# Fused cross-attention and MLP block in hand-synchronised Bass: split-precision float32r projections, two-pass softmax over stacked heads, and a slab-resident feed-forward

A Trainium2 kernel in raw Bass, reviewed for correctness before it was run.

## The reference

~~~python
import numpy as np
import jax
import jax.numpy as jnp
def _softmax(x, axis=-1):
    return jax.nn.softmax(x, axis=axis)
def _gelu(x):
    return jax.nn.gelu(x, approximate=True)
def _silu(x):
    return jax.nn.silu(x)
def _sigmoid(x):
    return jax.nn.sigmoid(x)
def _layernorm(x, axis=-1, eps=1e-05):
    m = jnp.mean(x, axis=axis, keepdims=True)
    v = jnp.var(x, axis=axis, keepdims=True)
    return (x - m) / jnp.sqrt(v + eps)
def _scatter_add(tgt, idx, src, axis=0):
    return tgt.at[idx].add(src)
def _segment_sum(src, seg, n):
    return jax.ops.segment_sum(src, seg, n)
kernel_name = 'mk_xattn_seq_d1_seqx_r4_95ed9b'
def setup_inputs(seed: int=0):
    np.random.seed(seed)
    _w = jnp.asarray
    def _rec_inputs():
        import jax
        import jax.numpy as jnp
        _rk = jax.random.key(seed)
        x = 7.22e-05 + 1 * jax.random.normal(jax.random.fold_in(_rk, 1), (4, 512, 512), jnp.float32)
        _lenS = 512 - jax.random.randint(jax.random.fold_in(_rk, 7), (4,), 0, max(1, 512 // 4) + 1, jnp.int32)
        _lenS2 = 512 - jax.random.randint(jax.random.fold_in(_rk, 8), (4,), 0, max(1, 512 // 4) + 1, jnp.int32)
        _ctx_2048P = jax.random.normal(jax.random.fold_in(_rk, 11), (4, 16, 512), jnp.float32)
        _ctx_2048c = jax.random.dirichlet(jax.random.fold_in(_rk, 511), 0.3 * jnp.ones((16,), jnp.float32), (4, 512))
        _ctx_2048t = jnp.einsum('bsk,bkd->bsd', _ctx_2048c, _ctx_2048P)
        _ctx_2048t = _ctx_2048t * jax.lax.rsqrt(jnp.mean(jnp.square(_ctx_2048t)) + 1e-12) * 0.953939
        ctx_2048 = 2.81802e-05 + 1.00001 * (_ctx_2048t + 0.3 * jax.random.normal(jax.random.fold_in(_rk, 611), (4, 512, 512), jnp.float32))
        _validS = jnp.arange(512)[None, :] < _lenS[:, None]
        _validS2 = jnp.arange(512)[None, :] < _lenS2[:, None]
        _causal = jnp.tril(jnp.ones((512, 512), dtype=bool))
        mask_BxS2_bf1 = jnp.ones((4, 512), dtype=bool)
        return (x, ctx_2048, mask_BxS2_bf1)
    x, ctx_2048, mask_BxS2_bf1 = _rec_inputs()
    def _L0_xattn_setup():
        import jax, jax.numpy as jnp
        import numpy as np
        D = 512
        H = 16
        HD = D // H
        INNER = 4 * D
        EPS = 1e-05
        def layer_norm(x, w, b):
            mu = jnp.mean(x, axis=-1, keepdims=True)
            var = jnp.mean(jnp.square(x - mu), axis=-1, keepdims=True)
            return (x - mu) * jax.lax.rsqrt(var + EPS) * w + b
        key = jax.random.key(seed)
        ks = jax.random.split(key, 12)
        B, LQ, LK = (4, 256, 512)
        std = 0.02
        inp = {'hidden_states': jax.random.normal(ks[0], (B, LQ, D), jnp.float32), 'encoder_hidden_states': jax.random.normal(ks[1], (B, LK, D), jnp.float32), 'encoder_attention_mask': jnp.ones((B, LK), dtype=bool), 'ln1_w': jnp.ones((D,), jnp.float32), 'ln1_b': jnp.zeros((D,), jnp.float32), 'q_w': jax.random.normal(ks[2], (D, D), jnp.float32) * std, 'q_b': jnp.zeros((D,), jnp.float32), 'k_w': jax.random.normal(ks[3], (D, D), jnp.float32) * std, 'k_b': jnp.zeros((D,), jnp.float32), 'v_w': jax.random.normal(ks[4], (D, D), jnp.float32) * std, 'v_b': jnp.zeros((D,), jnp.float32), 'cproj_w': jax.random.normal(ks[5], (D, D), jnp.float32) * std, 'cproj_b': jnp.zeros((D,), jnp.float32), 'ln2_w': jnp.ones((D,), jnp.float32), 'ln2_b': jnp.zeros((D,), jnp.float32), 'fc_w': jax.random.normal(ks[6], (D, INNER), jnp.float32) * std, 'fc_b': jnp.zeros((INNER,), jnp.float32), 'proj_w': jax.random.normal(ks[7], (INNER, D), jnp.float32) * std, 'proj_b': jnp.zeros((D,), jnp.float32)}
        return inp
    _L0_xattn_all = _L0_xattn_setup()
    _L0_xattn_in = {k: v for k, v in _L0_xattn_all.items() if k in ('ln1_w', 'ln1_b', 'q_w', 'q_b', 'k_w', 'k_b', 'v_w', 'v_b', 'cproj_w', 'cproj_b', 'ln2_w', 'ln2_b', 'fc_w', 'fc_b', 'proj_w', 'proj_b')}
    del _L0_xattn_all
    return {'x': x, 'ctx_2048': ctx_2048, 'mask_BxS2_bf1': mask_BxS2_bf1, 'L0_xattn_ln1_w': _L0_xattn_in['ln1_w'], 'L0_xattn_ln1_b': _L0_xattn_in['ln1_b'], 'L0_xattn_q_w': _L0_xattn_in['q_w'], 'L0_xattn_q_b': _L0_xattn_in['q_b'], 'L0_xattn_k_w': _L0_xattn_in['k_w'], 'L0_xattn_k_b': _L0_xattn_in['k_b'], 'L0_xattn_v_w': _L0_xattn_in['v_w'], 'L0_xattn_v_b': _L0_xattn_in['v_b'], 'L0_xattn_cproj_w': _L0_xattn_in['cproj_w'], 'L0_xattn_cproj_b': _L0_xattn_in['cproj_b'], 'L0_xattn_ln2_w': _L0_xattn_in['ln2_w'], 'L0_xattn_ln2_b': _L0_xattn_in['ln2_b'], 'L0_xattn_fc_w': _L0_xattn_in['fc_w'], 'L0_xattn_fc_b': _L0_xattn_in['fc_b'], 'L0_xattn_proj_w': _L0_xattn_in['proj_w'], 'L0_xattn_proj_b': _L0_xattn_in['proj_b']}
def reference(x, ctx_2048, mask_BxS2_bf1, L0_xattn_ln1_w, L0_xattn_ln1_b, L0_xattn_q_w, L0_xattn_q_b, L0_xattn_k_w, L0_xattn_k_b, L0_xattn_v_w, L0_xattn_v_b, L0_xattn_cproj_w, L0_xattn_cproj_b, L0_xattn_ln2_w, L0_xattn_ln2_b, L0_xattn_fc_w, L0_xattn_fc_b, L0_xattn_proj_w, L0_xattn_proj_b):
    import jax
    import jax.numpy as jnp
    def _L0_xattn_ref(hidden_states, encoder_hidden_states, encoder_attention_mask, ln1_w, ln1_b, q_w, q_b, k_w, k_b, v_w, v_b, cproj_w, cproj_b, ln2_w, ln2_b, fc_w, fc_b, proj_w, proj_b):
        import jax, jax.numpy as jnp
        import numpy as np
        D = 512
        H = 16
        HD = D // H
        INNER = 4 * D
        EPS = 1e-05
        def layer_norm(x, w, b):
            mu = jnp.mean(x, axis=-1, keepdims=True)
            var = jnp.mean(jnp.square(x - mu), axis=-1, keepdims=True)
            return (x - mu) * jax.lax.rsqrt(var + EPS) * w + b
        B, LQ, _ = hidden_states.shape
        LK = encoder_hidden_states.shape[1]
        residual = hidden_states
        x = layer_norm(hidden_states, ln1_w, ln1_b)
        q = (x @ q_w + q_b).reshape(B, LQ, H, HD).transpose(0, 2, 1, 3)
        k = (encoder_hidden_states @ k_w + k_b).reshape(B, LK, H, HD).transpose(0, 2, 1, 3)
        v = (encoder_hidden_states @ v_w + v_b).reshape(B, LK, H, HD).transpose(0, 2, 1, 3)
        scale = 1.0 / np.sqrt(HD).astype(np.float32)
        scores = jnp.einsum('bhqd,bhkd->bhqk', q, k) * scale
        mask = encoder_attention_mask[:, None, None, :]
        mask_value = jnp.finfo(scores.dtype).min
        scores = jnp.where(mask, scores, mask_value)
        attn = jax.nn.softmax(scores, axis=-1)
        out = jnp.einsum('bhqk,bhkd->bhqd', attn, v)
        out = out.transpose(0, 2, 1, 3).reshape(B, LQ, D)
        out = out @ cproj_w + cproj_b
        hidden = out + residual
        residual = hidden
        y = layer_norm(hidden, ln2_w, ln2_b)
        y = jax.nn.gelu(y @ fc_w + fc_b, approximate=True)
        y = y @ proj_w + proj_b
        return residual + y
    x = _L0_xattn_ref(x, ctx_2048, mask_BxS2_bf1, L0_xattn_ln1_w, L0_xattn_ln1_b, L0_xattn_q_w, L0_xattn_q_b, L0_xattn_k_w, L0_xattn_k_b, L0_xattn_v_w, L0_xattn_v_b, L0_xattn_cproj_w, L0_xattn_cproj_b, L0_xattn_ln2_w, L0_xattn_ln2_b, L0_xattn_fc_w, L0_xattn_fc_b, L0_xattn_proj_w, L0_xattn_proj_b)
    return x
_drawn_inputs = setup_inputs
def setup_inputs(seed=0):
    import zlib
    import numpy as np
    out = dict(_drawn_inputs(seed))
    spreads = {'L0_xattn_ln1_w': (1.0, 0.6),
     'L0_xattn_ln1_b': (0.0, 0.8),
     'L0_xattn_q_b': (0.0, 0.8),
     'L0_xattn_k_b': (0.0, 0.8),
     'L0_xattn_v_b': (0.0, 0.1),
     'L0_xattn_cproj_b': (0.0, 0.1),
     'L0_xattn_ln2_w': (1.0, 0.2),
     'L0_xattn_ln2_b': (0.0, 0.342),
     'L0_xattn_fc_b': (0.0, 0.1),
     'L0_xattn_proj_b': (0.0, 0.1)}
    factors = {'L0_xattn_q_w': 7.391, 'L0_xattn_k_w': 7.323}
    for name, (base, spread) in spreads.items():
        noise = np.random.default_rng([zlib.crc32(name.encode()), seed]).standard_normal(out[name].shape)
        drawn = base * np.exp(spread * noise) if base else spread * noise
        out[name] = jnp.asarray(drawn.astype(out[name].dtype))
    for name, factor in factors.items():
        out[name] = (out[name] * factor).astype(out[name].dtype)
    return out
~~~

## The kernel

A first version; none has passed the check yet.

The kernel computes layer norm, Q/K/V projections, 16-head cross attention, the output projection, a second layer norm and a GELU MLP for four batches in one program. Each fp32 operand of a projection is split into a float32r high and low part, and three products stand in for an fp32 matmul. Heads are handled in groups of four. A first score pass finds row maxima, and a second pass folds mask and negative maximum into the contraction as extra rows, so that one `Exp` gives the probabilities. An emission helper records every instruction with a semaphore token, and SBUF regions are reused from phase to phase to fit the whole working set on chip.

~~~python
import concourse.bass as bass
from concourse import mybir
from contextlib import ExitStack
def cross_attention_block(nc: bass.Bass, x, ctxT, mask, vecs, q_w, k_w, v_w, c_w, c_b, fc_w, pj_w, pj_b, out):
    F32 = mybir.dt.float32
    R = mybir.dt.float32r
    U8 = mybir.dt.uint8
    ALU = mybir.AluOpType
    ACT = mybir.ActivationFunctionType
    AX = mybir.AxisListType
    B, T, D, H = 4, 512, 512, 16
    SCALE = 1.0 / float(32 ** 0.5)
    EPS = 1e-5
    NS = 16
    NF = 16
    ctx = ExitStack()
    progs = {e: [] for e in ("sync", "scalar", "vector", "gpsimd", "tensor")}
    sems, counts = {}, {}
    def op(eng, sem, fn, *waits):
        if sem is not None:
            if sem not in sems:
                sems[sem] = ctx.enter_context(nc.semaphore("s_" + sem))
                counts[sem] = 0
            counts[sem] += 16 if sem.startswith("d_") else 1
        progs[eng].append((fn, [w for w in waits if w is not None], sem))
        return (sem, counts[sem]) if sem is not None else None
    def flush(name, eng):
        met = {}
        for fn, waits, sem in progs[name]:
            for s, v in waits:
                if met.get(s, 0) < v:
                    eng.wait_ge(sems[s], v)
                    met[s] = v
            ins = fn(eng)
            if sem is not None:
                ins.then_inc(sems[sem], 16 if sem.startswith("d_") else 1)
    with ctx:
        def sb(name, shape, dt):
            return ctx.enter_context(nc.sbuf_tensor(name, shape, dt))
        def phased(*kinds):
            made = []
            for n, (name, shape, dt) in enumerate(kinds):
                if n == len(kinds) - 1:
                    made.append(sb(name, shape, dt))
                else:
                    with nc.sbuf_tensor(name, shape, dt) as t:
                        made.append(t)
            return made
        BIG = sb("BIG", [128, 24576], R)
        WK, KP_, WK2 = phased(("WK", [128, 8192], R), ("Pt", [128, 8, 2, 512], F32), ("SLX", [128, 8192], R))
        RAWY, YT0 = phased(("RAWY", [128, 2, 4, 512], F32), ("YT0", [128, 2, 4, 512], R))
        with nc.sbuf_tensor("V", [128, 16, 512], F32) as V:
            pass
        YT1 = sb("YT1", [128, 2, 4, 512], R)
        HR = sb("HR", [128, 2, 2, 512], R)
        RW = sb("RW", [128, 2, 1024], F32)
        R0 = sb("R0", [128, 4, 512], F32)
        R1 = sb("R1", [128, 4, 512], F32)
        R2 = sb("R2", [128, 4, 512], F32)
        ident = sb("ident", [128, 128], F32)
        ones = sb("ones", [128, 32], F32)
        cbt = sb("cbt", [128, 512], F32)
        cols = sb("cols", [128, 28 + NF], F32)
        vec = cols[:, 0:28].rearrange("p (v k) -> p v k", k=4)
        fcb = cols[:, 28:28 + NF]
        st = sb("st", [128, 4, 6], F32)
        mv = sb("mv", [128, 2, 4, 2], F32)
        rs = sb("rs", [128, 2, 4], F32)
        ve = sb("ve", [128, 2, 4], F32)
        mh = sb("mh", [128, 4], F32)
        mx = sb("mx", [128, 2, 16], F32)
        ng = sb("ng", [128, 16], F32)
        rc = sb("rc", [128, 16], F32)
        mT = sb("mT", [16, 128], R)
        WQH, WQL = BIG[:, 0:2048], None
        WV = [BIG[:, i * 2048:(i + 1) * 2048].rearrange("p (k n) -> p k n", k=4) for i in range(2)]
        WKq = [WK[:, i * 2048:(i + 1) * 2048].rearrange("p (k n) -> p k n", k=4) for i in range(4)]
        CT = [[BIG[:, 4096 + (2 * i + s) * 2048:4096 + (2 * i + s + 1) * 2048].rearrange("p (k n) -> p k n", k=4)
               for s in range(2)] for i in range(2)]
        XT = [[BIG[:, 12288 + (2 * i + s) * 2048:12288 + (2 * i + s + 1) * 2048].rearrange("p (k n) -> p k n", k=4)
               for s in range(2)] for i in range(2)]
        QK = [BIG[:, 20480 + i * 1024:20480 + (i + 1) * 1024].rearrange("p (s n) -> p s n", s=2) for i in range(4)]
        WC = [BIG[:, 20480 + i * 2048:20480 + (i + 1) * 2048].rearrange("p (k n) -> p k n", k=4) for i in range(2)]
        STK = [[BIG[:, 4096 + (2 * i + s) * 2048:4096 + (2 * i + s + 1) * 2048].rearrange("p (j n) -> p j n", j=4)
                for s in range(2)] for i in range(3)]
        AT = [BIG[:, 16384 + s * 2048:16384 + (s + 1) * 2048].rearrange("p (g n) -> p g n", g=4) for s in range(2)]
        Pt = KP_
        YT = [YT0, YT1]
        def slab(f):
            base, off = (WK2, f * 2048) if f < 4 else (BIG, (f - 4) * 2048)
            return [base[:, off + i * 512:off + (i + 1) * 512] for i in range(4)]
        ps = [ctx.enter_context(nc.psum_tensor(f"ps{i}", [128, 2, 512], F32)) for i in range(4)]
        def bank(i):
            return ps[i // 2][:, i % 2, :]
        qs = nc.dram_tensor("qs", (NS, 2, 32, 4, 512), F32, kind="Internal").ap()
        ks = nc.dram_tensor("ks", (NS, 2, 32, 4, 512), F32, kind="Internal").ap()
        hd = nc.dram_tensor("hd", (16, 128, 512), F32, kind="Internal").ap()
        mk = nc.dram_tensor("mk", (B, 512), F32, kind="Internal").ap()
        xv = x.rearrange("b (c p) n -> b p c n", p=128)
        cv = ctxT.rearrange("b (k p) n -> b p k n", p=128)
        ov = out.rearrange("b (c p) n -> (b c) p n", p=128)
        kp = lambda w: w.rearrange("(k p) n -> p k n", p=128)
        def c_ident(e):
            return e.memset(ident[:, :], 0.0)
        t = op("gpsimd", "cst", c_ident)
        t_id = op("gpsimd", "cst", lambda e: e.affine_select(
            out=ident[:, :], in_=ident[:, :], compare_op=ALU.not_equal, fill=1.0, base=0,
            pattern=[[-1, 128]], channel_multiplier=1), t)
        t_ones = op("gpsimd", "cst", lambda e: e.memset(ones[:, :], 1.0))
        t_mh = op("gpsimd", "cst", lambda e: e.memset(mh[:, :], -0.5))
        raw = [RAWY[:, 0], RAWY[:, 1], R0[:, :, :], R1[:, :, :]]
        raw_free = [[], [], [], []]
        turn = [0]
        def load_raw(src):
            i = turn[0] % 4
            turn[0] += 1
            tok = op("sync", f"d_raw{i}", lambda e: e.dma_start(raw[i], src), *raw_free[i])
            return i, tok
        t_vec = None
        ctxs, xs = {}, {}
        r_wv = load_raw(kp(v_w))
        ctxs[0] = load_raw(cv[0])
        t_vec = op("scalar", "d_vec", lambda e: e.dma_start(cols[:, :], vecs))
        r_wk = load_raw(kp(k_w))
        xs[0] = load_raw(xv[0])
        t_cb = op("sync", "d_cb", lambda e: e.dma_start(cbt[:, :], c_b.partition_broadcast(128)))
        m8 = R2[0:4, 0, 0:128].bitcast(U8)
        mf = R2[0:4, 1, :]
        t_m8 = op("sync", "d_m8", lambda e: e.dma_start(m8, mask))
        t = op("vector", "v_mf", lambda e: e.tensor_scalar(mf, m8, 1.0, None, ALU.subtract), t_m8)
        t = op("vector", "v_mf", lambda e: e.tensor_scalar(mf, mf, 2.0 ** 127, None, ALU.mult), t)
        t_mk = op("scalar", "d_mk", lambda e: e.dma_start(mk, mf), t)
        def split_raw(r, hi, lo, he, le, *free):
            i, tok = r
            if he == "scalar":
                th = op("scalar", "a_hi", lambda e: e.activation(hi, raw[i], ACT.Copy), tok, *free)
            else:
                th = op("vector", "v_hi", lambda e: e.tensor_copy(hi, raw[i]), tok, *free)
            tl = op(le, "v_lo" if le == "vector" else "g_lo", lambda e: e.tensor_tensor(
                lo, raw[i], hi.bitcast(F32), ALU.subtract), th, tok, *free)
            raw_free[i] = [tl]
            return [th, tl]
        pm = [0]
        bank_free = {i: [] for i in range(8)}
        def mm3(outp, a, b, first=True, last=True):
            def f(e):
                for n, (u, v) in enumerate(((a[0], b[0]), (a[1], b[0]), (a[0], b[1]))):
                    ins = e.matmul(outp, u, v, start=first and n == 0, stop=last and n == 2)
                return ins
            return f
        def mm_block(outp, a_of, b_of):
            def f(e):
                for k in range(4):
                    ins = mm3(outp, a_of(k), b_of(k), first=k == 0, last=k == 3)(e)
                return ins
            return f
        ct_done, xt_done, v_done = {}, {}, {}
        ct_free, xt_free = {0: [], 1: []}, {0: [], 1: []}
        full = [R2[:, i, :] for i in range(4)]
        full_free = [[t_mk], [t_mk], [], []]
        nfull = [0]
        def norm_stats(src, slot, tag, *waits):
            for c in range(4):
                t = op("vector", "v_bn", lambda e, c=c: e.bn_stats(st[:, c, :], src[:, c, :]), *waits)
            for c in range(4):
                t2 = op("vector", "v_ag", lambda e, c=c: e.bn_aggr(mv[:, slot, c, :], st[:, c, :]), t)
            t3 = op("vector", "v_ve", lambda e: e.tensor_scalar(
                ve[:, slot, :], mv[:, slot, :, 1], EPS, None, ALU.add), t2)
            return op("gpsimd", "g_rs", lambda e: e.tensor_tensor(
                rs[:, slot, :], ve[:, slot, :], mh[:, :], ALU.pow), t3, t_mh)
        def norm_apply(src, slot, tok):
            for c in range(4):
                t = op("vector", "v_nm", lambda e, c=c: e.tensor_scalar(
                    src[:, c, :], src[:, c, :], mv[:, slot, c, 0:1], rs[:, slot, c:c + 1],
                    ALU.subtract, ALU.mult), tok)
            return t
        def turn_k(src, k, bk, *waits):
            def f(e):
                for c in range(4):
                    ins = e.transpose(bank(bk)[:, c * 128:(c + 1) * 128], src[:, c, k * 128:(k + 1) * 128], ident[:, :])
                return ins
            return op("tensor", "p_tr", f, t_id, *waits)
        def affine_split(k, bk, tt, w, b, hi, lo, fb, free):
            tf = op("vector", "v_fu", lambda e: e.tensor_scalar(
                fb, bank(bk), vec[:, w, k:k + 1], vec[:, b, k:k + 1], ALU.mult, ALU.add), tt, t_vec, *free)
            th = op("scalar", "a_xh", lambda e: e.activation(hi, fb, ACT.Copy), tf)
            tl = op("gpsimd", "g_xl", lambda e: e.tensor_tensor(lo, fb, hi.bitcast(F32), ALU.subtract), th)
            return tf, th, tl
        def xt_part(b):
            i, tok = xs[b]
            t = norm_stats(raw[i], b % 2, "x", tok)
            tn = norm_apply(raw[i], b % 2, t)
            done = []
            for k in range(4):
                tt = turn_k(raw[i], k, k, tn, *bank_free[k])
                n = nfull[0] % 4
                nfull[0] += 1
                tf, th, tl = affine_split(k, k, tt, 0, 1, XT[b % 2][0][:, k, :], XT[b % 2][1][:, k, :], full[n],
                                          full_free[n] + xt_free[b % 2])
                full_free[n] = [tl]
                bank_free[k] = [tf]
                done += [th, tl]
            raw_free[i] = [tt]
            xt_done[b] = done[-2:]
        kq_free = [[], [], [], []]
        nkq = [0]
        nbk = [0]
        sc_done = {}
        def proj_T(b, g, wt, w_done, acts, a_done, bias, scr, which):
            bk = 4 + nbk[0] % 4
            nbk[0] += 1
            tm = op("tensor", "p_pj", mm_block(
                bank(bk), lambda k: [w[:, k, g * 128:(g + 1) * 128] for w in wt],
                lambda k: [a[:, k, :] for a in acts]), *w_done, *a_done, *bank_free[bk])
            n = nkq[0] % 4
            nkq[0] += 1
            dst = QK[n]
            th = op("scalar", "a_qh", lambda e: e.activation(
                dst[:, 0, :], bank(bk), ACT.Identity, bias=vec[:, bias, g:g + 1]), tm, t_vec, *kq_free[n])
            tl = op("vector", "v_ql", lambda e: e.scalar_tensor_tensor(
                out=dst[:, 1, :], in0=bank(bk), scalar=vec[:, bias, g:g + 1], in1=dst[:, 0, :].bitcast(F32),
                op0=ALU.add, op1=ALU.subtract), th, t_vec)
            bank_free[bk] = [tl]
            for h, tok in ((0, th), (1, tl)):
                td = op("sync", f"d_qk{n}", lambda e, h=h: e.dma_start(
                    scr[4 * b + g, h].rearrange("d j t -> j d t"), dst[:, h, :].bitcast(F32)), tok)
            kq_free[n] = [td]
            sc_done[(which, 4 * b + g)] = td
            return tm
        def proj_V(b, c):
            bk = 4 + nbk[0] % 4
            nbk[0] += 1
            tm = op("tensor", "p_pj", mm_block(
                bank(bk), lambda k: [a[:, k, c * 128:(c + 1) * 128] for a in CT[b % 2]],
                lambda k: [w[:, k, :] for w in WV]), *wv_done, *ct_done[b], *bank_free[bk])
            tv = op("scalar", "a_v", lambda e: e.activation(V[:, 4 * b + c, :], bank(bk), ACT.Copy), tm)
            bank_free[bk] = [tv]
            v_done[b] = tv
            return tm
        wv_done = split_raw(r_wv, WV[0], WV[1], "vector", "vector")
        ct_done[0] = split_raw(ctxs[0], CT[0][0], CT[0][1], "scalar", "gpsimd")
        r_wq = load_raw(kp(q_w))
        wk_done = split_raw(r_wk, WKq[0], WKq[1], "scalar", "gpsimd")
        ctxs[1] = load_raw(cv[1])
        xt_part(0)
        wq_done = split_raw(r_wq, WKq[2], WKq[3], "scalar", "gpsimd")
        xs[1] = load_raw(xv[1])
        for b in range(B):
            for c in range(4):
                tm = proj_V(b, c)
            for g in range(4):
                tm = proj_T(b, g, WKq[0:2], wk_done, CT[b % 2], ct_done[b], 3, ks, "k")
            ct_free[b % 2] = [tm]
            if b + 1 < B:
                ct_done[b + 1] = split_raw(ctxs[b + 1], CT[(b + 1) % 2][0], CT[(b + 1) % 2][1], "scalar", "gpsimd",
                                           *ct_free[(b + 1) % 2])
                if b + 2 < B:
                    ctxs[b + 2] = load_raw(cv[b + 2])
                xt_part(b + 1)
                if b + 2 < B:
                    xs[b + 2] = load_raw(xv[b + 2])
            for g in range(4):
                tm = proj_T(b, g, WKq[2:4], wq_done, XT[b % 2], xt_done[b], 2, qs, "q")
            xt_free[b % 2] = [tm]
        t_p0 = tm
        stk_free = {0: [ct_free[0][0]], 1: [ct_free[1][0]], 2: [xt_free[0][0]]}
        stk_done = {}
        t_row = {}
        def load_stack(s):
            n = s % 3
            Q_, K_ = STK[n]
            both = lambda scr: scr[s].rearrange("h d j t -> (h d) j t")
            if s < 3:
                t1 = op("gpsimd", "g_one", lambda e: e.memset(Q_[96:98, :, :].bitcast(F32), 1.0), *stk_free[n])
                t1 = op("gpsimd", "g_one", lambda e: e.memset(K_[96:98, :, :].bitcast(F32), 1.0), *stk_free[n])
                t_row[n] = t1
            w = [sc_done[("q", s)], sc_done[("k", s)], t_row[n], t_mk, *stk_free[n]]
            qd, kd = Q_.bitcast(F32), K_.bitcast(F32)
            for d, src in ((qd[0:64], both(qs)), (kd[32:96], both(ks)), (qd[64:96], qs[s, 0]), (kd[0:32], ks[s, 0]),
                           (kd[96:97], mk[s // 4:s // 4 + 1].rearrange("o (a t) -> o a t", a=1).broadcast_to([1, 4, 512]))):
                t = op("sync", f"d_st{n}", lambda e, d=d, src=src: e.dma_start(d, src), *w)
            stk_done[s] = t
        u_free = [list(bank_free[0]) + list(bank_free[1]), list(bank_free[2]) + list(bank_free[3]),
                  list(bank_free[4]) + list(bank_free[5])]
        nu = [0]
        mx_free = [[], []]
        mx_part = {}
        m_done = {}
        stk_p1 = {}
        def max_unit(s, n):
            hp, qc = n % 2, n // 2
            u = nu[0] % 3
            nu[0] += 1
            Q_, K_ = STK[s % 3]
            def f(e):
                for i in range(2):
                    j = 2 * hp + i
                    ins = e.matmul(ps[u][:, i, :], Q_[0:97, j, qc * 128:(qc + 1) * 128], K_[0:97, j, :],
                                   start=True, stop=True)
                return ins
            tm = op("tensor", "p_s1", f, stk_done[s], *u_free[u])
            mo = mx[:, s % 2, :].rearrange("p (j c) -> p j c", j=4)[:, 2 * hp:2 * hp + 2, qc]
            tv = op("vector", "v_mx", lambda e: e.tensor_reduce(mo, ps[u][:, :, :], AX.X, ALU.max), tm, *mx_free[s % 2])
            u_free[u] = [tv]
            mx_part[s] = tv
        mt_free = []
        def max_rows(s):
            tn = op("vector", "v_ng", lambda e: e.tensor_scalar(ng[:, :], mx[:, s % 2, :], -1.0, None, ALU.mult),
                    mx_part[s], *ng_free)
            mx_free[s % 2] = [tn]
            tp = op("tensor", "p_mt", lambda e: e.transpose(bank(7)[0:16, 0:128], ng[:, :], ident[:, :]), tn,
                    t_id, *bank_free[7])
            ng_free[:] = [tp]
            ta = op("scalar", "a_mt", lambda e: e.activation(mT[:, :], bank(7)[0:16, 0:128], ACT.Copy), tp, *mt_free)
            bank_free[7] = [ta]
            q97 = STK[s % 3][0].bitcast(F32)[97:98, :, :]
            td = op("sync", "d_m", lambda e: e.dma_start(q97, mT[:, :].bitcast(F32)), ta)
            mt_free[:] = [td]
            m_done[s] = td
        ng_free = []
        p_done, p_read = {}, {i: [] for i in range(8)}
        p_last = {}
        def exp_unit(s, kc, hp):
            u = nu[0] % 3
            nu[0] += 1
            Q_, K_ = STK[s % 3]
            def f(e):
                for i in range(2):
                    j = 2 * hp + i
                    ins = e.matmul(ps[u][:, i, :], K_[0:98, j, kc * 128:(kc + 1) * 128], Q_[0:98, j, :],
                                   start=True, stop=True)
                return ins
            tm = op("tensor", "p_s2", f, stk_done[s], m_done[s], *u_free[u])
            r = (2 * (4 * s + kc) + hp) % 8
            ta = op("scalar", "a_ex", lambda e: e.activation(Pt[:, r, :, :], ps[u][:, :, :], ACT.Exp, scale=SCALE),
                    tm, t_p0, *p_read[r])
            u_free[u] = [ta]
            p_read[r] = []
            p_done[(s, kc, hp)] = ta
            stk_free[s % 3] = [tm]
        acc_done, acc_free = {}, [[], []]
        def add_unit(s, kc, hp):
            r = (2 * (4 * s + kc) + hp) % 8
            acc = R0[:, 2 * hp:2 * hp + 2, :]
            if kc == 0:
                return
            a = Pt[:, (r - 2) % 8, :, :] if kc == 1 else acc
            w = [p_done[(s, kc, hp)], p_done[(s, kc - 1, hp)]]
            w += acc_free[hp] if kc == 1 else [acc_done[(s, hp)]]
            eng, sem = ("vector", "v_ac") if (kc, hp) == (3, 1) else ("gpsimd", "g_ac")
            t = op(eng, sem, lambda e: e.tensor_tensor(acc, a, Pt[:, r, :, :], ALU.add), *w)
            acc_done[(s, hp)] = t
            p_read[r].append(t)
            if kc == 1:
                p_read[(r - 2) % 8].append(t)
        pv_done = {}
        def pv(s, kc):
            b, g = divmod(s, 4)
            def f(e):
                for j in range(4):
                    r = (2 * (4 * s + kc) + j // 2) % 8
                    c = (4 * g + j) * 32
                    ins = e.matmul(bank(6)[32 * j:32 * j + 32, :], V[:, 4 * b + kc, c:c + 32], Pt[:, r, j % 2, :],
                                   start=kc == 0, stop=kc == 3)
                return ins
            w = list(bank_free[6]) if kc == 0 else []
            t = op("tensor", "p_pv", f, p_done[(s, kc, 0)], p_done[(s, kc, 1)], v_done[b], *w)
            for hp in range(2):
                p_read[(2 * (4 * s + kc) + hp) % 8].append(t)
            if kc == 3:
                ta = op("scalar", "a_pv", lambda e: e.activation(R1[:, 0, :], bank(6), ACT.Copy), t, *att_free)
                bank_free[6] = [ta]
                pv_done[s] = ta
        att_free = []
        at_free = []
        t1_free = []
        at_done = {}
        def finish(s):
            g = s % 4
            def f(e):
                for j in range(4):
                    ins = e.matmul(bank(7)[32 * j:32 * j + 32, :], ones[:, :], R0[:, j, :], start=True, stop=True)
                return ins
            ts = op("tensor", "p_sm", f, acc_done[(s, 0)], acc_done[(s, 1)], t_ones, *bank_free[7])
            acc_free[0], acc_free[1] = [ts], [ts]
            t = op("vector", "v_t1", lambda e: e.transpose(R1[:, 1, :], bank(7)), ts)
            bank_free[7] = [t]
            t = op("vector", "v_rc", lambda e: e.reciprocal(rc[:, :], R1[:, 1, 0:512:32]), t)
            t = op("vector", "v_t2", lambda e: e.transpose(
                R1[:, 2, :].rearrange("p (a b) -> p a b", b=32),
                rc[:, :].rearrange("p (a o) -> p a o", o=1).broadcast_to([128, 16, 32])), t)
            tm = op("vector", "v_at", lambda e: e.tensor_tensor(R1[:, 3, :], R1[:, 0, :], R1[:, 2, :], ALU.mult),
                    t, pv_done[s], *t1_free)
            att_free[:] = [tm]
            w = list(at_free) if g == 0 else []
            th = op("scalar", "a_ah", lambda e: e.activation(
                AT[0][:, g, :], R1[:, 3, :], ACT.Identity, bias=vec[:, 4, g:g + 1]), tm, *w)
            tl = op("vector", "v_al", lambda e: e.scalar_tensor_tensor(
                out=AT[1][:, g, :], in0=R1[:, 3, :], scalar=vec[:, 4, g:g + 1], in1=AT[0][:, g, :].bitcast(F32),
                op0=ALU.add, op1=ALU.subtract), th)
            t1_free[:] = [tl]
            at_done[s] = [th, tl]
        hd_done = {}
        xr_free = [list(full_free[i]) for i in range(4)]
        def x_plus_bias(b):
            toks = []
            for c in range(4):
                t = op("sync", f"d_xr{c}", lambda e, c=c: e.dma_start(R2[:, c, :], xv[b][:, c, :]), *xr_free[c])
                toks.append(op("gpsimd", "g_xc", lambda e, c=c: e.tensor_tensor(
                    R2[:, c, :], R2[:, c, :], cbt[:, :], ALU.add), t, t_cb))
            return toks
        def cproj(b, toks):
            for h in range(2):
                u = nu[0] % 3
                nu[0] += 1
                def f(e, h=h, u=u):
                    for i in range(2):
                        c = 2 * h + i
                        ins = mm_block(ps[u][:, i, :], lambda k: [a[:, k, c * 128:(c + 1) * 128] for a in AT],
                                       lambda k: [w[:, k, :] for w in WC])(e)
                    return ins
                tm = op("tensor", "p_cp", f, *wc_done, *at_done[4 * b + 3], *at_done[4 * b + 2], *u_free[u])
                for i in range(2):
                    c = 2 * h + i
                    tv = op("vector", "v_hd", lambda e, i=i, c=c, u=u: e.tensor_tensor(
                        R2[:, c, :], ps[u][:, i, :], R2[:, c, :], ALU.add), tm, toks[c])
                    td = op("sync", f"d_hd{c}", lambda e, c=c: e.dma_start(hd[4 * b + c], R2[:, c, :]), tv)
                    xr_free[c] = [td]
                    hd_done[4 * b + c] = td
                u_free[u] = [tv]
            at_free[:] = [tm]
        ti = op("sync", "d_wc", lambda e: e.dma_start(R0[:, :, :], kp(c_w)), *raw_free[2])
        load_stack(0)
        load_stack(1)
        load_stack(2)
        wfree = [kq_free[0][0], kq_free[1][0], kq_free[2][0], kq_free[3][0]]
        th = op("vector", "v_wc", lambda e: e.tensor_copy(WC[0], R0[:, :, :]), ti, *wfree)
        tl = op("vector", "v_wc", lambda e: e.scalar_tensor_tensor(
            out=WC[1], in0=R0[:, :, :], scalar=1.0, in1=WC[0].bitcast(F32), op0=ALU.mult, op1=ALU.subtract), th)
        wc_done = [tl]
        acc_free[0], acc_free[1] = [tl], [tl]
        att_free[:] = list(raw_free[3])
        at_free[:] = list(xt_free[1])
        bank_free[6] = list(bank_free[6])
        maxes = [(s, n) for s in range(NS) for n in range(8)]
        nm = [0]
        def next_max():
            if nm[0] < len(maxes):
                s, n = maxes[nm[0]]
                nm[0] += 1
                max_unit(s, n)
                if n == 7:
                    return s
            return None
        for _ in range(12):
            s = next_max()
            if s is not None:
                max_rows(s)
        late = None
        NI = 4 * NS
        xtoks = {}
        for i in range(NI + 4):
            s, kc = divmod(i, 4)
            if i < NI:
                if kc == 0 and s + 2 < NS and s >= 1:
                    load_stack(s + 2)
                for hp in range(2):
                    exp_unit(s, kc, hp)
                    r = next_max()
                    if late is not None:
                        max_rows(late)
                        late = None
                    if r is not None:
                        late = r
                for hp in range(2):
                    add_unit(s, kc, hp)
            if 1 <= i <= NI:
                pv(*divmod(i - 1, 4))
            if i >= 5 and i % 4 == 1:
                finish((i - 5) // 4)
            if i % 16 == 8 and i < NI:
                xtoks[i // 16] = x_plus_bias(i // 16)
            if i >= 19 and i % 16 == 3:
                cproj((i - 19) // 16, xtoks[(i - 19) // 16])
        t_v = ("p_pv", counts["p_pv"])
        t_pe1 = ("p_cp", counts["p_cp"])
        r0_free = [("p_sm", counts["p_sm"])]
        g_tmp = [R1[:, 0, :], R1[:, 1, :]]
        g_free = [[att_free[0]], [att_free[0]]]
        fu = [R1[:, 2, :], R1[:, 3, :]]
        fu_free = [[t1_free[0]], [t1_free[0]]]
        ty_free = [[t_pe1] , []]
        t_pb = op("sync", "d_pb", lambda e: e.dma_start(cbt[:, :], pj_b.partition_broadcast(128)),
                  ("g_xc", counts["g_xc"]))
        last_s = [("p_s2", counts["p_s2"]), ("p_cp", counts["p_cp"]), ("p_pv", counts["p_pv"]),
                  ("g_ac", counts["g_ac"]), ("v_ac", counts["v_ac"])]
        rw_free = [[t_v], [t_v]]
        slab_done = {}
        def load_slab(f):
            n = f % 2
            op("sync", f"d_w{n}", lambda e: e.dma_start(
                RW[:, n, 0:512].rearrange("p (k n) -> p k n", k=4), kp(fc_w)[:, :, f * 128:(f + 1) * 128]), *rw_free[n])
            t = op("sync", f"d_w{n}", lambda e: e.dma_start(RW[:, n, 512:1024], pj_w[f * 128:(f + 1) * 128, :]),
                   *rw_free[n])
            sl = slab(f)
            done = []
            for i in range(2):
                src = RW[:, n, 512 * i:512 * i + 512]
                th = op("vector", "v_sh", lambda e, i=i, src=src: e.tensor_copy(sl[2 * i], src), t, *last_s)
                tl = op("gpsimd", "g_sl", lambda e, i=i, src=src: e.tensor_tensor(
                    sl[2 * i + 1], src, sl[2 * i].bitcast(F32), ALU.subtract), th)
                done += [th, tl]
            rw_free[n] = [done[3]]
            slab_done[f] = done[2:]
        yt_done = {}
        def ln2(b):
            for c in range(4):
                t = op("sync", "d_h0", lambda e, c=c: e.dma_start(R0[:, c, :], hd[4 * b + c]),
                       hd_done[4 * b + c], *r0_free)
            ts = norm_stats(R0, b % 2, "y", t)
            return norm_apply(R0, b % 2, ts)
        def yt_k(b, k, tn):
            bk = 6 + k % 2
            Y = YT[b % 2]
            tt = turn_k(R0, k, bk, tn, *bank_free[bk])
            n = k % 2
            tf, th, tl = affine_split(k, bk, tt, 5, 6, Y[:, 0, k, :], Y[:, 1, k, :], fu[n],
                                      fu_free[n] + yt_free[b % 2])
            bank_free[bk] = [tf]
            fu_free[n] = [tl]
            yt_done[b] = [th, tl]
            if k == 3:
                r0_free[:] = [tt]
        yt_free = [list(raw_free[0]) + list(raw_free[1]), [t_v]]
        load_slab(0)
        tn = ln2(0)
        for k in range(4):
            yt_k(0, k, tn)
        load_slab(1)
        for i in range(3):
            for q in (2 * i, 2 * i + 1):
                bank_free[q] = list(u_free[i])
        h_done = {}
        h_free = [[t_v], [t_v]]
        hb_free = [list(xr_free[c]) for c in range(4)]
        hb_done = {}
        def fc(i):
            b, f = divmod(i, NF)
            bk = 4 + i % 2
            sl = slab(f)
            Y = YT[b % 2]
            tm = op("tensor", "p_fc", mm_block(
                bank(bk), lambda k: [sl[s][:, k * 128:(k + 1) * 128] for s in range(2)],
                lambda k: [Y[:, s, k, :] for s in range(2)]),
                *slab_done[f], *yt_done[b], *bank_free[bk])
            if f == NF - 1:
                yt_free[b % 2] = [tm]
            n = i % 2
            tg = op("scalar", "a_g", lambda e: e.activation(
                g_tmp[n], bank(bk), ACT.Gelu_apprx_tanh, bias=fcb[:, f:f + 1]), tm, *g_free[n])
            bank_free[bk] = [tg]
            th = op("vector", "v_hh", lambda e: e.tensor_copy(HR[:, n, 0, :], g_tmp[n]), tg, *h_free[n])
            tl = op("vector", "v_hl", lambda e: e.tensor_tensor(
                HR[:, n, 1, :], g_tmp[n], HR[:, n, 0, :].bitcast(F32), ALU.subtract), th)
            g_free[n] = [tl]
            h_done[i] = [tl]
        def pj(i):
            b, f = divmod(i, NF)
            n = i % 2
            sl = slab(f)
            w = []
            if f == 0:
                for c in range(4):
                    w += bank_free[c]
            for c in range(4):
                tm = op("tensor", "p_pr", mm3(
                    bank(c), [HR[:, n, s, c * 128:(c + 1) * 128] for s in range(2)], [sl[2], sl[3]],
                    first=f == 0, last=f == NF - 1), *h_done[i], *(bank_free[c] if f == 0 else []))
                if f == NF - 1:
                    to = op("vector", "v_o", lambda e, c=c: e.tensor_tensor(
                        R2[:, c, :], bank(c), R2[:, c, :], ALU.add), tm, hb_done[(b, c)])
                    bank_free[c] = [to]
                    td = op("sync", f"d_o{c}", lambda e, c=c: e.dma_start(ov[4 * b + c], R2[:, c, :]), to)
                    hb_free[c] = [td]
            h_free[n] = [tm]
        tn = None
        NI = B * NF
        for i in range(NI + 1):
            b, f = divmod(i, NF)
            if i < NI:
                if b == 0 and 1 <= f < NF - 1:
                    pass
                fc(i)
            if i >= 1:
                pj(i - 1)
            if b == 0 and f + 2 < NF:
                load_slab(f + 2)
            if i < NI:
                if f == 1:
                    for c in range(4):
                        t = op("sync", f"d_hb{c}", lambda e, c=c, b=b: e.dma_start(R2[:, c, :], hd[4 * b + c]),
                               *hb_free[c])
                        hb_done[(b, c)] = op("gpsimd", "g_hb", lambda e, c=c: e.tensor_tensor(
                            R2[:, c, :], R2[:, c, :], cbt[:, :], ALU.add), t, t_pb)
                if b + 1 < B:
                    if f == 3:
                        tn = ln2(b + 1)
                    if 6 <= f < 10:
                        yt_k(b + 1, f - 6, tn)
        for c in range(4):
            s, v = hb_free[c][0]
            progs["sync"].append((None, [(s, v)], None))
        def flush_all(name, eng):
            tail = [p for p in progs[name] if p[0] is None]
            progs[name] = [p for p in progs[name] if p[0] is not None]
            flush(name, eng)
            for _, waits, _ in tail:
                for s, v in waits:
                    eng.wait_ge(sems[s], v)
        block = ctx.enter_context(nc.Block())
        @block.sync
        def _(eng):
            flush_all("sync", eng)
        @block.scalar
        def _(eng):
            flush_all("scalar", eng)
        @block.gpsimd
        def _(eng):
            flush_all("gpsimd", eng)
        @block.vector
        def _(eng):
            flush_all("vector", eng)
        @block.tensor
        def _(eng):
            flush_all("tensor", eng)
_PRE = "L0_xattn_"
_COLS = ["ln1_w", "ln1_b", "q_b", "k_b", "v_b", "ln2_w", "ln2_b", "fc_b"]
_REST = ["q_w", "k_w", "v_w", "cproj_w", "cproj_b", "fc_w", "proj_w", "proj_b"]
def kernel(**inputs):
    import numpy as _np
    import concourse.bacc as _bacc
    from concourse import mybir as _mybir
    from concourse.bass_utils import run_bass_kernel_spmd as _run
    nc = _bacc.Bacc("TRN2", target_bir_lowering=False, num_devices=1)
    data = {"x": _np.asarray(inputs["x"]),
            "ctxT": _np.asarray(inputs["ctx_2048"]).transpose(0, 2, 1),
            "mask": _np.asarray(inputs["mask_BxS2_bf1"]).view(_np.uint8)}
    data["vecs"] = _np.concatenate([_np.asarray(inputs[_PRE + n]).reshape(-1, 128).T for n in _COLS], axis=1)
    for n in _REST:
        data[n] = _np.asarray(inputs[_PRE + n])
    arrays, args = {}, []
    for n, a in data.items():
        a = _np.ascontiguousarray(a)
        arrays[f"in_{n}"] = a
        args.append(nc.dram_tensor(f"in_{n}", a.shape, _mybir.dt.from_np(a.dtype), kind="ExternalInput").ap())
    args.append(nc.dram_tensor("out_0", (4, 512, 512), _mybir.dt.float32, kind="ExternalOutput").ap())
    cross_attention_block(nc, *args)
    r = _run(nc, [arrays], core_ids=[0])
    return r.results[0]["out_0"]
~~~

## The check

The check is the build for the chip, then a run in the instruction-level simulator with its race detector on. The run must end, and the outputs must be finite and agree with the reference within bounds. The ways it can end:

A. it passes
B. a data race: two accesses to the same memory (SBUF, PSUM or DRAM) that nothing orders, a PSUM bank conflict among them
C. a semaphore race: a wait that different increments can meet, or an increment or clear that is not ordered with a wait and can change what the wait sees
D. deadlock or hang: instructions wait on each other for ever, whether the build finds the cycle, the simulator stops, or the run times out
E. NaN or inf turns up in an output or on the way
F. wrong values: finite, but they differ from the reference by more than the check allows
G. a read of memory that was never written or still holds another tile's data, or an access out of bounds
H. the build refuses the kernel: no space, an operand or instruction that the hardware rules do not allow, or a check of the builder such as low-precision accumulation
I. the chip stops the program with an error

## The review, before the run

**Deadlock.** `op` only hands out tokens for instructions already emitted, and each engine replays in emission order. Emission order is therefore a valid schedule, and no cycle is possible.

**Space.** BIG is 96 KiB, WK/Pt/SLX share 32, RAWY/YT0 share 16, V shares 32 with YT1+HR+RW, and R0–R2 take 24. With the small tiles this is about 204 KiB, under the roughly 208 usable.

**Semaphores.** Each name has one issuing engine. Where several DMAs share one (`d_qk`, `d_st`, `d_w`, `d_h0`), the wait takes the full total, and the next batch is issued only after that wait. Safe.

**Projection phase.** The `raw` rotation (turns 0–10) always waits on the last split or transpose of its slot. CT, XT, QK and banks 0–7 are covered by `ct_free`, `xt_free`, `kq_free` and `bank_free`. Safe.

**Stacks.** `load_stack(s + 2)` waits on the last `p_s2` of s-1. Max units reach s+2 at kc=2, after that load is emitted. Row 97 is written by `d_m` and awaited through `m_done`. The rows give hi·hi + lo·hi + hi·lo + mask − max. Safe.

**Pt slots.** The slot is 2·kc+hp. `p_read` collects the PV and add readers before the next `a_ex`. Safe.

**MLP phase.** `last_s`, `t_v`, `r0_free`, `hb_free` and `yt_free` cover the reused regions. Banks 0–3 accumulate, 4–5 serve fc and 6–7 the transposes. Safe.

**The accumulator R0 deserves the least trust.** There is one copy, `acc = R0[:, 2 * hp:2 * hp + 2, :]`, shared by all groups. `add_unit` overwrites it at kc=1 and `finish` reads it by `e.matmul(..., ones[:, :], R0[:, j, :], ...)`. The guard is `acc_free[hp]`, set inside `finish` to `[ts]`.

The loop order at i=5 (s=1, kc=1) is as follows.
- `add_unit(1, 1, 0)` and `add_unit(1, 1, 1)` are emitted first. `acc_free` still holds the `v_wc` token from setup, so beyond the two exps they wait on nothing relevant. They write all four rows of R0 with group 1's partial sums.
- Then `if i >= 5 and i % 4 == 1: finish((i - 5) // 4)` emits `finish(0)`, whose matmuls read R0 as group 0's sums.

With counts: group 0 uses `g_ac` 1–5 plus `v_ac` 1, so `p_sm` for group 0 waits `g_ac >= 5` and `v_ac >= 1`. The overwriting adds are `g_ac` 6 and 7. They wait for `a_ex` of (1,0) and (1,1), and those exps depend on `p_s2` matmuls that sit before `p_sm` in PE order. Nothing makes the adds wait for `p_sm`, and nothing makes `p_sm` wait for the adds.

GpSimd writes and TensorE reads the same bytes with no order between them. The bank 7 wait does not help, because it comes from `a_mt` or `v_t1`.

The guard stays one group late for the whole loop: `add_unit(2, 1, ·)` waits for `finish(0)`, not `finish(1)`. PV(1,0) also sits on PE before `p_sm`, so the adds have ample time to run first. The denominators of group 0 would then be group 1's partial sums, so values would go wrong too. The race detector should report the unordered pair first. Emitting `finish` before the adds, or double-buffering R0, would close it.

**Smaller doubts.** Two DMAs pair different shapes with equal counts: `[128,512]` to `[4,32,512]`, and `[16,128]` to `[1,4,512]`. `ALU.pow` runs on GpSimd, and the float32r operands arrive through bitcast DMAs. Any of these could be refused by the build, but each looks deliberate and is consistent in element order.

Chances: A 2%, B 83%, C 2%, D 1%, E 1%, F 3%, G 1%, H 6%, I 1%.

Forecast: B

## The result

The version failed with a data race.

~~~text
RaceCondition: Serialization hazard (Pool instruction with Q7 core 6 writing SBUF partitions 96-111 then Pool instruction with Q7 core 0 writing SBUF partitions 96-111): the earlier instruction is Pool instruction #35 and engine Pool is only synchronized with Pool instructions through #31 when the current instruction issues; two Q7 cores both reading, or both writing, the same 16 SBUF partitions at the same time can corrupt data and hang the Pool engine (seen on trn2 hardware). Make the Pool engine wait for the earlier instruction's completion before it issues the current one.
Earlier instruction:
I-1491 :  PL TensorTensor wait:S[s_a_xh]>=16 out=[dt.float32r@BIG_set+19968:[[24576, 128], [1, 512]]] in=[dt.float32@R2_set+1536:[[2048, 128], [1, 512]], dt.float32@BIG_set+17920:[[24576, 128], [1, 512]]] op=AluOpType.subtract  update:S[s_g_xl]++1
Current instruction:
I-1493 :  PL Memset wait:S[s_p_pj]>=32 out=[dt.float32@BIG_set+2363392:[[24576, 2], [1, 2048]]] mode=Const constant=1065353216  update:S[s_g_one]++1
~~~

## The repair

A later version passed the same check. Against the failing version:

~~~diff
--- before.py
+++ after.py
@@ -271,8 +271,8 @@
             Q_, K_ = STK[n]
             both = lambda scr: scr[s].rearrange("h d j t -> (h d) j t")
             if s < 3:
-                t1 = op("gpsimd", "g_one", lambda e: e.memset(Q_[96:98, :, :].bitcast(F32), 1.0), *stk_free[n])
-                t1 = op("gpsimd", "g_one", lambda e: e.memset(K_[96:98, :, :].bitcast(F32), 1.0), *stk_free[n])
+                t1 = op("vector", "v_one", lambda e: e.memset(Q_[96:98, :, :].bitcast(F32), 1.0), *stk_free[n])
+                t1 = op("vector", "v_one", lambda e: e.memset(K_[96:98, :, :].bitcast(F32), 1.0), *stk_free[n])
                 t_row[n] = t1
             w = [sc_done[("q", s)], sc_done[("k", s)], t_row[n], t_mk, *stk_free[n]]
             qd, kd = Q_.bitcast(F32), K_.bitcast(F32)
@@ -472,11 +472,13 @@
                         late = None
                     if r is not None:
                         late = r
+                if i >= 5 and i % 4 == 1:
+                    finish(s - 1)
                 for hp in range(2):
                     add_unit(s, kc, hp)
             if 1 <= i <= NI:
                 pv(*divmod(i - 1, 4))
-            if i >= 5 and i % 4 == 1:
+            if i > NI and i % 4 == 1:
                 finish((i - 5) // 4)
             if i % 16 == 8 and i < NI:
                 xtoks[i // 16] = x_plus_bias(i // 16)
~~~

## Which parts matter

Each of these was run through the same check:

- only the part of the repair at lines 274 to 275 (from `t1 = op("gpsimd", "g_one", lambda e: e.memset(Q_[96:98, :, :].bitcast(`) of the failing version: failed with a data race ("RaceCondition: Single-core race (core 0) / WRITE(R0) without proper synchronization with prior op WRITE(R0) which is Pool instruction #40, but this WRITE is only synchronized with Pool instructions through #39. / Prior Instruction I-1505 :  PL TensorTensor wait:S[s_g_ac]>=3 out=[dt.float32@R0_set:[[2048, 128], [1, 1024]]] in=[dt.float32@R0_set:[[2048, 128], [1, 1024]], dt.float32@Pt_set+6144:[[8192, 128], [1, 1024]]] op=AluOpType.add  update:S[s_g_ac]++1")
- only the part of the repair at lines 475 to 475 (from `for hp in range(2):`) of the failing version: failed with a data race, as before
- the repair without its part at lines 274 to 275 (from `t1 = op("gpsimd", "g_one", lambda e: e.memset(Q_[96:98, :, :].bitcast(`) of the failing version: failed with a data race, as before
- the repair without its part at lines 479 to 479 (from `if i >= 5 and i % 4 == 1:`) of the failing version: failed with a data race ("RaceCondition: Single-core race (core 0) / READ(R0) without proper synchronization with prior op WRITE(R0) which is Pool instruction #41, but this READ is only synchronized with Pool instructions through #40. / Prior Instruction I-1538 :  PL TensorTensor wait:S[s_p_sm]>=1 out=[dt.float32@R0_set:[[2048, 128], [1, 1024]]] in=[dt.float32@Pt_set:[[8192, 128], [1, 1024]], dt.float32@Pt_set+2048:[[8192, 128], [1, 1024]]] op=AluOpType.add  update:S[s_g_ac]++1")

## Why

The failing version has two independent races. The tool reports the one that comes first in the program: the fill of two rows in `load_stack`.

**First race: the memset on Pool.** `load_stack` issues `op("gpsimd", "g_one", lambda e: e.memset(Q_[96:98, :, :].bitcast(F32), 1.0), *stk_free[n])`. The message prints its output at BIG+2363392 with two rows of pitch 24576. Since 96 × 24576 = 2359296, that is partition 96, column 4096, which is `STK[0][0]`, so this is `load_stack(0)`.

Its wait is `s_p_pj`>=32. Each batch issues 12 `p_pj` (4 V, 4 K, 4 Q), so number 32 is the last K projection of b=2, held in `ct_free[0]`. That wait covers the last readers of the bytes being filled, but not the `g_xl` instructions of b=3, which are emitted after it.

The earlier instruction waits on `s_a_xh`>=16. `xt_part` runs four times with four `a_xh` each, so this is the `g_xl` of b=3, k=3. Its output at column 19968 is `XT[1][1][:, 3, :]`. It covers all 128 partitions, and by the message Q7 core 6 writes 96-111.

The memset starts at partition 96, and the message assigns that write to core 0. The columns differ, so no byte is shared. The hazard is two Pool cores writing the same 16 partitions with no wait between the instructions.

Pool is said to be synchronised through #31. Counting back over four `g_xl` from #35, #31 is the `g_rs` of the same `xt_part`. The wait on `a_xh` reaches that far and no further.

**Second race: R0.** The run with only the memset part repaired shows it. At i=5, `add_unit(1, 1, 0)` is emitted before `finish(0)`, while `acc_free` still holds the setup token `v_wc`.

The prior write in that message waits on `s_g_ac`>=3 and reads Pt at 6144, which is slot 6. It is the fifth `g_ac`, the add of group 0 at kc=3, hp=0. The message does not print the later write, but the next write to those rows in the code is the add of group 1 at kc=1. No token orders it after the fifth `g_ac`.

**The repair.** Moving the two memsets to `"vector"` removes the Pool instructions that start at partition 96. This removes the cause: the data dependence was already covered by `stk_free`.

Calling `finish(s - 1)` before the adds makes `acc_free` the fresh `p_sm` token. `p_sm` itself waits on `acc_done` of the previous group, so final add, reduction and overwrite form a chain. A later message prints the add with `wait:S[s_p_sm]>=1`, which is that order.

The condition `i > NI` keeps only the call at i=65, for group 15. With the old condition left in, `finish` runs a second time after the adds. That run failed with an unordered READ of R0 against Pool instruction #41.

The memset part and the changed condition are each needed, since leaving out either one failed. The early `finish` alone, or the whole repair without the memset part, failed as before. The memset part alone failed on R0.

**Not settled.** A wait on the last `g_xl` added to the Pool memsets, as the message advises, was not run. Whether the R0 race gives wrong numbers in a given run is not shown either.

## On a chip

The tool message says that such an overlap of Q7 cores can corrupt data and hang the Pool engine, and that this was seen on trn2 hardware; no chip run of this kernel is shown. The R0 race could do harm too, since by the code `finish` may sum rows that the next group has already overwritten, which gives wrong softmax denominators.

## The review in hindsight

The letter was right, but the reported race was missed. The "Stacks" paragraph checks the `load_stack` token, `m_done` and the meaning of the extra rows, and never mentions the `g_one` memsets. The order of those memsets against the Pool instructions before them was not examined.

The code showed part of the danger. The memset's only wait is `*stk_free[n]`, a TensorE token. The Pool instruction before it is a 128-partition `g_xl` that this wait does not cover, and the memset covers only `Q_[96:98, :, :]`. The GPSIMD Engine Reference page of the Trainium skill says that consecutive Pool instructions are no barrier between Q7 cores. It does not say that core 0 serves a write starting at partition 96, so the exact rule comes only from the tool.

The R0 analysis named a real second race, and "Emitting `finish` before the adds" is one half of the repair. The step "The race detector should report the unordered pair first" was right that a race would be reported rather than wrong values, but not about the pair: the memset fault comes earlier, and once that is gone the tool reports a write to R0 against an earlier Pool write, not a GpSimd write against a TensorE read.

## What to carry to other kernels

When one accumulator serves successive groups, the call that refreshes its "free" token must be emitted before the next group's first write, or that write takes a stale token. One reported race does not rule out a second behind it; here both had to be repaired before the check passed.
